# A change to a kernel

A Trainium2 kernel in raw Bass. Each change is traced through the code before it is run; then its result is given, and at the end why.

## The inputs

The reference program's inputs, by name, type and shape:

~~~text
L0_attn_x: float32 [4, 4096, 512]
L0_attn_w_in: float32 [1024, 512]
L0_attn_b_in: float32 [1024]
L0_attn_w_dt: float32 [512, 512]
L0_attn_b_dt: float32 [512]
L0_attn_A_log: float32 [512, 16]
L0_attn_w_B: float32 [16, 512]
L0_attn_b_B: float32 [16]
L0_attn_w_C: float32 [16, 512]
L0_attn_b_C: float32 [16]
L0_attn_D: float32 [512]
L0_attn_w_out: float32 [512, 512]
L0_attn_b_out: float32 [512]
L0_attn_gamma: float32 [512]
L0_attn_beta: float32 [512]
L0_ffn_Win: float32 [512, 64]
L0_ffn_bin_: float32 [64]
L0_ffn_W1: float32 [64, 16]
L0_ffn_b1: float32 [64, 16]
L0_ffn_W2: float32 [64, 16]
L0_ffn_b2: float32 [64]
L0_ffn_Wout: float32 [64, 512]
L0_ffn_bout: float32 [512]
L0_c: float32 [4, 512]
L0_wmod: float32 [512, 3072]
~~~

## The kernel

This version passes the check below. Parts that the changes do not touch are left out, as marked.

~~~python
def build_program(nc, ap, B, L, D, N, M, INNER):
    import concourse.bass as bass
    from concourse import mybir
    from contextlib import ExitStack
    f32 = mybir.dt.float32
    f32r = mybir.dt.float32r
    ALU = mybir.AluOpType
    ACT = mybir.ActivationFunctionType
    T = 128
    P = 128
    KD = D // P
    NB = L // T
    U = 64
    SU = T // U
    UNITS = KD * SU
    G = T // 32
    HN = N // 2
    J = INNER // 2
    EPS = 1e-5
    ctx = ExitStack()
    with ctx:
        def sb(name, shape, dt=f32):
            return ctx.enter_context(nc.sbuf_tensor(name, shape, dt))
        def pb(name, shape):
            return ctx.enter_context(nc.psum_tensor(name, shape, f32))
        def sem(name):
            return ctx.enter_context(nc.semaphore(name))
# ... lines 28 to 64 left out
        dt_t = sb("dt_t", [P, 2, KD, T])
        u_hi = sb("u_hi", [P, D], f32r)
        u_lo = sb("u_lo", [P, D], f32r)
        u_st = sb("u_st", [P, G, D], f32r)
        cb_t = sb("cb_t", [2 * N, T])
        c_st = sb("c_st", [2 * 32, T], f32r)
        b_st = sb("b_st", [P, G, N], f32r)
        b_dg = sb("b_dg", [P, 2, G, N, 32], f32r)
        c_bc = sb("c_bc", [P, 2, N, T])
        decay = sb("decay", [P, KD, SU, N, U])
        dec0 = sb("dec0", [P, 2, SU, N])
        carry = sb("carry", [P, N])
        hs = sb("hs", [P, 4, N, U])
# ... lines 78 to 81 left out
        h2_t = sb("h2_t", [P, KD, T])
        rel = sb("rel", [P, J, T])
        t1 = rel[:, 0:D // T, :].rearrange("p a b -> p (a b)")
        gm = sb("gm", [P, T])
        c_tmp = gm[:, 0:KD * B].rearrange("p (k b) -> p k b", k=KD)
        norm = sb("norm", [P, 3, 10])
        st, mv, lv, rstd = ([norm[:, n, a:z] for n in range(3)] for a, z in ((0, 6), (6, 8), (8, 9), (9, 10)))
        eps = sb("eps", [P, 1])
        idle = sb("idle", [P, 1])
        work = decay[:, :, :, :, :].rearrange("p a b c d -> p (a b c d)")
        wm4 = work[:, 0:KD * 4 * D].rearrange("p (k n) -> p k n", k=KD)
        wmg = work[:, 0:KD * 2 * D].rearrange("p (k n) -> p k n", k=KD)
        row = lambda n: work[:, (2 * KD + n) * D:(2 * KD + n + 1) * D]
        gamma_b, beta_b, wout_b, bout_b, sign, gate_a, gate_b = (row(n) for n in range(7))
        c_rep = row(7).rearrange("p (k n) -> p k n", k=KD)
        b_out = x_res[0:1, 0, :]
        bout_g = sign[64:65]
        b_ps = pb("b_ps", [P, 2, N * U])
        dn = [pb(f"dense{n}", [P, 512]) for n in range(3)]
        pre_ps = dn[2]
        c_bank = [dn[n] for n in (0, 0, 1, 0)]
        small = pb("small", [P, T])
        y_ps = s_ps = small[:, :]
        cb_ps = small[0:2 * N, :]
        bst_ps = small[:, 0:G * N]
        Q = 16
        N_WEIGHTS = 4 + 5 * 2 + 6
        once = """w_loaded b2_loaded wm_loaded wmg_loaded rows_loaded const_zeroed const_masks sel_copied
        neg_done scal_done c_exp c_one c_rcp silu_c mods_ps mods_done c_rep_done gates_ps sign_done gate_done
        bhi_split batch_ready""".split()
        per_block = {
            "SP": dict(ust_loaded=4 * G * Q),
            "Pool": dict(u_done=1, xres_done=1, prod_done=UNITS, tg_done=1, x1_done=1),
            "PE": dict(xt_ps=1, xs_ps=1, v_ps=1, u_ps=1, z_ps=1, cb_made=1, bst_made=1, cbc_ps=4,
                       b_ps_done=UNITS, y_ps_done=KD, ust_free=1, res_ps=1, pre_made=1, x2t_ps=1, s_made=1, g_made=1, out_ps=1),
            "ACT": dict(lv0_done=1, lv1_done=1, lv2_done=1, rstd0_done=1, rstd1_done=1, rstd2_done=1,
                        h_done=KD, ab_done=1, ev_done=1, lnv_done=1, uhi_done=1, ez_done=1, lz_done=1,
                        sig_done=1, cb_done=1, cbc_done=4, dec_done=2 * KD, h2_done=KD, rel_done=J),
            "DVE": dict(st0_done=1, st1_done=1, st2_done=1, mv0_done=1, mv1_done=1, mv2_done=1, xn_done=1,
                        xs_done=1, v_done=1, dt_done=1, ulo_done=1, z_done=1, sz_done=1, chi_done=1,
                        clo_done=1, brep_done=1, bhi_done=1, blo_done=2, bdg_done=1, dec0_done=KD,
                        dec_zeroed=KD, carry_done=UNITS, b_fixed=UNITS, scan_done=UNITS, state_saved=KD,
                        pair_done=KD, yx_done=KD, yz_done=KD, t1_done=1, xn2_done=1, gm_done=1, out_done=1),
        }
        S = {n: sem(n) for n in once + [n for names in per_block.values() for n in names]}
        x_loaded = [sem("x_loaded_even"), sem("x_loaded_odd")]
        stored = [sem("stored_even"), sem("stored_odd")]
        FIRST = 4
        def count_up(eng, name):
            for n, v in per_block[name].items():
                eng.sem_inc(S[n], FIRST * v)
        def x_count(k, p):
            return k * (Q // 2) + (Q - p * (Q // 2))
        def batches(eng, start, part):
            with eng.Fori(0, B) as batch:
                start(batch)
                k = batch * NB + FIRST
                for m, on in ((-2, "e"), (-1, "ef"), (0, "efs"), (1, "efsb")):
                    part(k + m, m % 2, on)
                with eng.Fori(0, (NB - 4) // 2) as pair:
                    for m in (2, 3):
                        part(k + pair * 2 + m, m % 2, "efsbc")
                for m, on in ((-2, "fsbc"), (-1, "sbc"), (0, "bc"), (1, "c")):
                    part(k + (NB + m), m % 2, on)
        blk = ctx.enter_context(nc.Block(no_gpsimd_drain=True))
        @blk.sync
        def _(sp):
            count_up(sp, "SP")
            for n in range(2):
                sp.sem_inc(x_loaded[n], FIRST * Q // 2)
                sp.sem_inc(stored[n], FIRST * Q // 2)
            def load(dst, src):
                sp.dma_start(dst, src).then_inc(S["w_loaded"], Q)
            sp.dma_start(c_t[:, :, :], ap["c_t"]).then_inc(S["c_exp"], Q)
            load(w_in[:, :, :], ap["w_in_t"].rearrange("(k p) n -> p k n", p=P))
            load(w_dt[:, :, :], ap["w_dt_t"].rearrange("(k p) n -> p k n", p=P))
            load(w_out[:, :, :], ap["w_out_t"].rearrange("(k p) n -> p k n", p=P))
            load(w_cb[:, :, :], ap["w_cb_t"].rearrange("(k p) n -> p k n", p=P))
            for h in range(2):
                load(win2[:, :, h * M:(h + 1) * M], ap["Win"].rearrange("(k p) n -> p k n", p=P))
                load(bin2[h * M:(h + 1) * M, :], ap["bin"].rearrange("(p a) -> p a", a=1))
                for dst, src in ((w1, "W1"), (b1, "b1"), (w2, "W2")):
                    load(dst[h * M:(h + 1) * M, :], ap[src][:, h * J:(h + 1) * J])
            load(b_out, ap["b_out"].rearrange("(a n) -> a n", a=1))
            load(b_in[:, :], ap["b_in_c"])
# ... lines 167 to 169 left out
            load(neg_a[:, :, :], ap["A_log_c"])
            sp.wait_ge(S["const_zeroed"], 7)
            sp.dma_start(b2[0:M, :], ap["b2"].rearrange("(p a) -> p a", a=1)).then_inc(S["b2_loaded"], Q)
            sp.wait_ge(S["sel_copied"], 1)
            for n, v in enumerate((0, 1, 3, 4)):
                sp.dma_start(wm4[:, :, n * D:(n + 1) * D],
                             ap["wmod"][:, v * D:(v + 1) * D].rearrange("(k p) n -> p k n", p=P)
                             ).then_inc(S["wm_loaded"], Q)
            sp.wait_ge(S["mods_ps"], 1)
            def load_x(k, p):
                sp.dma_start(x_in[:, p, :], ap["x"][bass.ds((k - FIRST) * T, T), :]).then_inc(x_loaded[p], Q)
            def start(batch):
                k = batch * NB + FIRST
                sp.wait_ge(S["out_done"], k)
                for n, v in enumerate((2, 5)):
                    sp.dma_start(wmg[:, :, n * D:(n + 1) * D],
                                 ap["wmod"][:, v * D:(v + 1) * D].rearrange("(k p) n -> p k n", p=P)
                                 ).then_inc(S["wmg_loaded"], Q)
                for dst, src in ((gamma_b, "gamma"), (beta_b, "beta"), (bout_b, "bout")):
                    sp.dma_start(dst, ap[src].rearrange("(a n) -> a n", a=1).to_broadcast([P, D])
                                 ).then_inc(S["rows_loaded"], Q)
                for h in range(2):
                    sp.dma_start(wout_b[h * M:(h + 1) * M, :], ap["Wout"]).then_inc(S["rows_loaded"], Q)
                load_x(k, 0)
                load_x(k + 1, 1)
            def part(s, p, on):
                f, c, e = s + 1, s - 2, s + 2
                if "c" in on:
                    sp.wait_ge(S["out_done"], c + 1)
                    sp.dma_start(ap["out"][bass.ds((c - FIRST) * T, T), :], x_res[:, p, :]).then_inc(stored[p], Q)
                if "s" in on and "e" in on:
                    sp.wait_ge(S["xres_done"], s + 1)
                    load_x(e, p)
                if "f" in on:
                    sp.wait_ge(S["ust_free"], f + 1)
                    for quad, (src, done) in enumerate(((u_hi, "uhi_done"), (u_hi, "uhi_done"),
                                                        (u_lo, "ulo_done"), (u_lo, "ulo_done"))):
                        sp.wait_ge(S[done], f + 1)
                        for g in range(G):
                            sp.dma_start(u_st[32 * quad:32 * quad + 32, g, :].bitcast(f32),
                                         src[32 * g:32 * g + 32, :].bitcast(f32)).then_inc(S["ust_loaded"], Q)
            batches(sp, start, part)
            for n in range(2):
                sp.wait_ge(stored[n], (B * NB + FIRST) * Q // 2)
        @blk.gpsimd
        def _(gp):
            count_up(gp, "Pool")
            f_sel = work[0:64, 0:N * P].rearrange("p (n c) -> p n c", n=N)
            for t, v in ((ident, 0.0), (mask, 0.0), (sel_b, 0.0), (ones, 1.0), (bias_rows, 0.0), (b2, 0.0)):
                gp.memset(t[:, :].bitcast(f32), v).then_inc(S["const_zeroed"], 1)
            gp.memset(f_sel, 0.0).then_inc(S["const_zeroed"], 1)
            gp.wait_ge(S["const_zeroed"], 7)
            def select(view, base, pattern, n):
                gp.affine_select(out=view, in_=view, compare_op=ALU.not_equal, fill=1.0, base=base,
                                 pattern=pattern, channel_multiplier=1).then_inc(S["const_masks"], 1)
                gp.wait_ge(S["const_masks"], n)
            select(ident[:, :], 0, [[-1, P]], 1)
            for q in range(4):
                select(mask[:, :], -32 * q, [[-1, 32]], 2 + q)
            select(sel_b[:, :], -N, [[-1, N]], 6)
            for q in range(2):
                select(f_sel, -32 * q, [[-1, N], [0, P]], 7 + q)
            def start(batch):
                gp.wait_ge(S["batch_ready"], batch + 1)
            def part(s, p, on):
                f, b, q = s + 1, s - 1, 1 - p
                for u in range(UNITS):
                    j, half = u // SU, u % SU
                    if u == 5 and "f" in on:
                        gp.wait_ge(S["dt_done"], f + 1)
                        gp.wait_ge(S["u_ps"], f)
                        gp.tensor_tensor(u_t[:, :, :], dt_t[:, q, :, :], xs_t[:, q, :, :], ALU.mult
# ... lines 242 to 248 left out
                    if "s" in on:
                        gp.wait_ge(S["scan_done"], s * UNITS + (u + 1))
                        if u == 0:
                            gp.wait_ge(S["cbc_done"], s * 4 + 4)
                        if half == 0:
                            gp.wait_ge(S["y_ps_done"], s * KD + (j - 1))
                        gp.tensor_tensor(pr[:, j % 2, :, half * U:(half + 1) * U], hs[:, u % 4, :, :],
                                         c_bc[:, p, :, half * U:(half + 1) * U], ALU.mult
                                         ).then_inc(S["prod_done"], 1)
                    if u == 3 and "s" in on:
                        gp.wait_ge(x_loaded[p], x_count(s, p))
                        gp.wait_ge(stored[p], x_count(s - 2, p))
                        gp.tensor_tensor(x_res[:, p, :], x_in[:, p, :], shift[:, :], ALU.add
                                         ).then_inc(S["xres_done"], 1)
            batches(gp, start, part)
        @blk.tensor
        def _(pe):
            count_up(pe, "PE")
            mm = nc.tensor.matmul
            pe.wait_ge(S["w_loaded"], Q * N_WEIGHTS)
            pe.wait_ge(S["const_masks"], 8)
            pe.wait_ge(S["silu_c"], 1)
            pe.wait_ge(S["wm_loaded"], Q * 4)
            for m in range(4 * KD):
                for j in range(KD):
                    last = mm(dn[0][:, m * B:(m + 1) * B], wm4[:, j, m * P:(m + 1) * P], c_t[:, j, :],
                              start=(j == 0), stop=(j == KD - 1))
            last.then_inc(S["mods_ps"], 1)
            pe.wait_ge(S["mods_done"], 2)
            def start(batch):
                pe.wait_ge(S["c_rep_done"], batch + 1)
                pe.wait_ge(S["wmg_loaded"], batch * (2 * Q) + 2 * Q)
                pe.wait_ge(S["out_done"], batch * NB + FIRST)
                for n in range(2):
                    for j in range(KD):
                        last = mm(dn[n][:, :], c_rep[:, j, :], wmg[:, j, n * D:(n + 1) * D],
                                  start=(j == 0), stop=(j == KD - 1))
                last.then_inc(S["gates_ps"], 1)
                pe.wait_ge(S["batch_ready"], batch + 1)
            def scan_input(s, p, u):
                j, half = u // SU, u % SU
                if u == 0:
                    pe.wait_ge(S["bdg_done"], s + 1)
                    pe.wait_ge(S["ust_loaded"], s * (4 * G * Q) + 4 * G * Q)
                pe.wait_ge(S["scan_done"], s * UNITS + (u - 1))
                for g in range(2):
                    for h in range(2):
                        bank = b_ps[:, u % 2, h * 512:(h + 1) * 512].rearrange("p (n t) -> p n t", t=U)
                        last = mm(bank[:, :, g * 32:(g + 1) * 32],
                                  u_st[:, 2 * half + g, j * P:(j + 1) * P],
                                  b_dg[:, p, 2 * half + g, h * HN:(h + 1) * HN, :], start=True, stop=True)
                last.then_inc(S["b_ps_done"], 1)
            def sum_states(s, j):
                pe.wait_ge(S["pair_done"], s * KD + (j + 1))
                for n in range(HN):
                    last = mm(y_ps, ident[:, :], pr[:, j % 2, n, :], start=(n == 0),
                              stop=(n == HN - 1))
                last.then_inc(S["y_ps_done"], 1)
            def broadcast_c(f, part4):
                pe.wait_ge(S["clo_done"], f + 1)
                for n in range(4):
                    if part4 == 1 and n == 1:
                        last.then_inc(S["ust_free"], 1)
                    last = mm(c_bank[part4][:, n * T:(n + 1) * T], sel_c[:, 4 * part4 + n, :], c_st[:, :],
                              start=True, stop=True)
                last.then_inc(S["cbc_ps"], 1)
            def transpose4(dst, src, ready):
                for j in range(KD):
                    last = nc.tensor.transpose(dst[:, j * P:(j + 1) * P], src[:, j * P:(j + 1) * P], ident[:, :])
                last.then_inc(ready, 1)
            def project(dst, w, col, src, ready):
                for m in range(KD):
                    for j in range(KD):
                        last = mm(dst[:, m * T:(m + 1) * T], w[:, j, col + m * P:col + (m + 1) * P], src[:, j, :],
                                  start=(j == 0), stop=(j == KD - 1))
                last.then_inc(ready, 1)
            def part(s, p, on):
                f, b, c, q = s + 1, s - 1, s - 2, 1 - p
                small_read = lambda name, v: pe.wait_ge(S[name], v)
                for u in range(UNITS):
                    if u == 0:
                        if "b" in on:
                            pe.wait_ge(S["h2_done"], b * KD)
                            mm(pre_ps[:, :], ones[0:64, :], bias_rows[0:64, :], start=True, stop=False)
                            for j in range(KD):
                                last = mm(pre_ps[:, j * P:(j + 1) * P], h_t[:, q, j, :], ident[:, :], start=False,
                                          stop=False)
                            last.then_inc(S["res_ps"], 1)
                        if "c" in on:
                            if "b" in on:
                                small_read("yx_done", b * KD + 3)
                            pe.wait_ge(S["h2_done"], c * KD + KD)
                            for j in range(KD):
                                last = mm(s_ps, win2[:, j, :], h2_t[:, j, :], start=(j == 0), stop=(j == KD - 1))
                            last.then_inc(S["s_made"], 1)
                        if "f" in on:
                            pe.wait_ge(S["cbc_done"], f * 4)
                            pe.wait_ge(S["xn_done"], f + 1)
                            transpose4(dn[0], xn, S["xt_ps"])
                        if "s" in on:
                            scan_input(s, p, 0)
                            scan_input(s, p, 1)
                    if u == 1:
                        if "s" in on:
                            scan_input(s, p, 2)
                        if "b" in on:
                            small_read("rel_done", b * J)
                            sum_states(b, KD - 1)
                        if "c" in on:
                            if "f" in on:
                                pe.wait_ge(S["h_done"], f * KD + KD)
                            pe.wait_ge(S["rel_done"], c * J + J)
                            for j in range(J):
                                last = mm(dn[0][:, 0:T], w2_dg[:, j, :], rel[:, j, :], start=(j == 0),
                                          stop=(j == J - 1))
                            last.then_inc(S["g_made"], 1)
                    if u == 2:
                        if "s" in on:
                            scan_input(s, p, 3)
                        if "f" in on:
                            pe.wait_ge(S["h_done"], f * KD + KD)
                            if "c" in on:
                                pe.wait_ge(S["gm_done"], c + 1)
                            project(dn[0], w_in, 0, h_t[:, q, :, :], S["xs_ps"])
                        if "c" in on:
                            if "s" in on:
                                pe.wait_ge(S["z_done"], s + 1)
                            pe.wait_ge(S["gm_done"], c + 1)
                            mm(dn[1][:, :], ones[64:P, :], bias_rows[64:P, :], start=True, stop=False)
                            mm(dn[1][:, :], gm[:, :], wout_g[:, :], start=False, stop=True
                               ).then_inc(S["out_ps"], 1)
                    if u == 3:
                        if "f" in on:
                            small_read("yx_done", f * KD - KD)
                            pe.wait_ge(S["xs_done"], f + 1)
                            for j in range(KD):
# ... lines 385 to 387 left out
                        if "s" in on:
                            scan_input(s, p, 4)
                        if "f" in on:
                            project(dn[0], w_dt, 0, xs_t[:, q, :, :], S["v_ps"])
                        if "s" in on:
                            if "f" in on:
                                small_read("cb_done", f + 1)
                            sum_states(s, 0)
                    if u == 4:
                        if "s" in on:
                            scan_input(s, p, 5)
                        if "b" in on:
                            pe.wait_ge(S["yz_done"], b * KD + KD)
# ... lines 401 to 404 left out
                        if "f" in on:
                            if "s" in on:
                                small_read("yx_done", s * KD + 1)
                            pe.wait_ge(S["brep_done"], f + 1)
                            for g in range(G):
# ... lines 410 to 413 left out
                    if u == 5:
                        if "s" in on:
                            scan_input(s, p, 6)
                        if "f" in on:
                            pe.wait_ge(S["v_done"], f + 1)
                            broadcast_c(f, 0)
                            if "c" in on:
                                pe.wait_ge(S["out_done"], c + 1)
                            elif "s" in on:
                                pe.wait_ge(S["z_done"], s + 1)
                            pe.wait_ge(S["u_done"], f + 1)
                            transpose4(dn[1], u_t[:, :, :].rearrange("p a b -> p (a b)"), S["u_ps"])
                        if "s" in on:
                            if "f" in on:
                                small_read("blo_done", f * 2 + 2)
                            sum_states(s, 1)
                    if u == 6:
                        if "s" in on:
                            scan_input(s, p, 7)
                        if "f" in on:
                            for part4, bank_read, v in ((1, "cbc_done", f * 4 + 1), (2, "ulo_done", f + 1),
                                                        (3, "cbc_done", f * 4 + 2)):
                                pe.wait_ge(S[bank_read], v)
                                broadcast_c(f, part4)
                            pe.wait_ge(S["cbc_done"], f * 4 + 3)
                            project(dn[1], w_in, D, h_t[:, q, :, :], S["z_ps"])
                    if u == 7:
                        if "b" in on:
                            pe.wait_ge(S["t1_done"], b + 1)
                            pe.wait_ge(S["xn2_done"], b + 1)
                            transpose4(pre_ps, xn2, S["x2t_ps"])
                        if "s" in on:
                            small_read("yx_done", s * KD + 2)
                            sum_states(s, 2)
            batches(pe, start, part)
        @blk.scalar
        def _(act):
            count_up(act, "ACT")
            A = nc.scalar.activation
            nc.scalar.preload_act_table_set("natural_log_exp_and_others")
            act.wait_ge(S["c_exp"], Q)
            A(c_tmp[:, :, :], c_t[:, :, :], ACT.Exp, scale=-1.0).then_inc(S["c_exp"], 1)
            act.wait_ge(S["w_loaded"], Q * N_WEIGHTS)
            A(neg_a[:, :, :], neg_a[:, :, :], ACT.Exp).then_inc(S["neg_done"], 1)
            def start(batch):
                act.wait_ge(S["scal_done"], 1)
                act.wait_ge(S["batch_ready"], batch + 1)
            def decays(k, p, j, h):
                if h == 0:
                    if j == 0:
                        act.wait_ge(S["dt_done"], k + 1)
                    act.wait_ge(S["scan_done"], k * UNITS + (SU * (j + 1) - UNITS))
                for n in range(h * HN, (h + 1) * HN):
                    last = A(decay[:, j, :, n, :], dt_t[:, p, j, :].rearrange("p (s t) -> p s t", s=SU), ACT.Exp,
                             scale=neg_a[:, j, n:n + 1])
                last.then_inc(S["dec_done"], 1)
            def inv_std(n, k):
                act.wait_ge(S[f"mv{n}_done"], k + 1)
                A(lv[n][:, :], mv[n][:, 1:2], ACT.Ln, bias=eps[:, :]).then_inc(S[f"lv{n}_done"], 1)
                act.wait_ge(S[f"lv{n}_done"], k + 1)
                A(rstd[n][:, :], lv[n][:, :], ACT.Exp, scale=-0.5).then_inc(S[f"rstd{n}_done"], 1)
            def modulate(dst, psum, done, scale, shift_):
                for j in range(KD):
                    A(dst[:, j, :], psum[:, j * T:(j + 1) * T], ACT.Identity, scale=mod[:, scale + j:scale + j + 1],
                      bias=mod[:, shift_ + j:shift_ + j + 1]).then_inc(done, 1)
            def copy_c(f, q, part4):
                act.wait_ge(S["cbc_ps"], f * 4 + (part4 + 1))
                A(c_bc[:, q, 4 * part4:4 * part4 + 4, :], c_bank[part4][:, :].rearrange("p (n t) -> p n t", n=4),
                  ACT.Copy).then_inc(S["cbc_done"], 1)
            def part(s, p, on):
                f, b, c, e, q = s + 1, s - 1, s - 2, s + 2, 1 - p
                for u in range(UNITS):
# ... lines 486 to 493 left out
                            A(rel[:, j, :], s_ps, ACT.Relu, scale=w1[:, j:j + 1], bias=b1[:, j:j + 1]
                              ).then_inc(S["rel_done"], 1)
                    if u == 0 and "f" in on:
                        act.wait_ge(S["xt_ps"], f + 1)
                        act.wait_ge(S["res_ps"], f - 1)
                        modulate(h_t[:, q, :, :], dn[0], S["h_done"], KD, 0)
                    if u == 3 and "f" in on:
                        act.wait_ge(S["cb_made"], f + 1)
                        act.wait_ge(S["brep_done"], f)
                        A(cb_t[:, :], cb_ps, ACT.Identity, bias=b_cb[:, :]).then_inc(S["cb_done"], 1)
                    if u == 2 and "s" in on:
                        act.wait_ge(S["z_done"], s + 1)
                        act.wait_ge(S["dt_done"], s + 1)
                        A(ez[:, :, :], sz_t[:, p, :, :], ACT.Exp, scale=-1.0).then_inc(S["ez_done"], 1)
                        act.wait_ge(S["ez_done"], s + 1)
                        A(ez[:, :, :], ez[:, :, :], ACT.Ln, bias=1.0).then_inc(S["lz_done"], 1)
                        act.wait_ge(S["lz_done"], s + 1)
                        A(ez[:, :, :], ez[:, :, :], ACT.Exp, scale=-1.0).then_inc(S["sig_done"], 1)
                    if u == 4 and "f" in on:
                        act.wait_ge(S["v_done"], f + 1)
                        act.wait_ge(S["sz_done"], f)
                        A(ev[:, :, :], v_t[:, :, :], ACT.Abs).then_inc(S["ab_done"], 1)
                        act.wait_ge(S["ab_done"], f + 1)
                        A(ev[:, :, :], ev[:, :, :], ACT.Exp, scale=-1.0).then_inc(S["ev_done"], 1)
                        act.wait_ge(S["ev_done"], f + 1)
                        A(ev[:, :, :], ev[:, :, :], ACT.Ln, bias=1.0).then_inc(S["lnv_done"], 1)
                    if u == 5 and "b" in on:
                        inv_std(1, b)
                    if u == 5 and "f" in on:
                        act.wait_ge(S["prod_done"], f * UNITS - UNITS)
                        copy_c(f, q, 0)
                        act.wait_ge(S["ust_loaded"], f * (4 * G * Q))
                        act.wait_ge(S["u_ps"], f + 1)
                        A(u_hi[:, :], dn[1][:, :], ACT.Copy).then_inc(S["uhi_done"], 1)
                    if u == 6:
                        if "f" in on:
                            decays(f, q, 0, 0)
                            for part4 in (1, 2, 3):
                                copy_c(f, q, part4)
                        if "b" in on:
                            inv_std(2, b)
                        if "e" in on:
                            inv_std(0, e)
                        if "f" in on:
                            decays(f, q, 0, 1)
                    if u == 7 and "b" in on:
                        act.wait_ge(S["x2t_ps"], b + 1)
                        act.wait_ge(S["s_made"], b)
                        modulate(h2_t, pre_ps, S["h2_done"], 3 * KD, 2 * KD)
                    if u == 7 and "f" in on:
                        decays(f, q, 1, 0)
            batches(act, start, part)
        @blk.vector
        def _(dve):
            count_up(dve, "DVE")
            V = nc.vector
            dve.wait_ge(S["const_masks"], 8)
            V.tensor_copy(sel_c[:, :, :], work[0:64, 0:N * P].rearrange("p (n c) -> p n c", n=N)
                          ).then_inc(S["sel_copied"], 1)
            V.memset(eps[:, :], EPS)
            dve.wait_ge(S["c_exp"], Q + 1)
            V.tensor_scalar(c_tmp[:, :, :], c_tmp[:, :, :], 1.0, None, ALU.add).then_inc(S["c_one"], 1)
            dve.wait_ge(S["c_one"], 1)
# ... lines 557 to 570 left out
            dve.wait_ge(S["mods_ps"], 1)
            for n, plus in enumerate((0.0, 1.0, 0.0, 1.0)):
                last = V.tensor_scalar(mod_all[:, n * KD:(n + 1) * KD, :],
                                       dn[0][:, n * KD * B:(n + 1) * KD * B].rearrange("p (m b) -> p m b", b=B),
                                       plus, None, ALU.add)
            last.then_inc(S["mods_done"], 2)
            def start(batch):
# ... lines 578 to 584 left out
                dve.wait_ge(S["gates_ps"], batch + 1)
                for n, gate in enumerate((gate_a, gate_b)):
                    V.tensor_scalar(sign, dn[n][:, :], 0.0, 2.0, ALU.is_ge, ALU.mult).then_inc(S["sign_done"], 1)
                    dve.wait_ge(S["sign_done"], batch * 6 + (3 * n + 1))
# ... lines 589 to 605 left out
            def set_aside(s, j):
                dve.wait_ge(S["dec_done"], s * (2 * KD) + (2 * j + 2))
                V.tensor_copy(dec0[:, j % 2, :, :], decay[:, j, :, :, 0]).then_inc(S["dec0_done"], 1)
            def zero(s, j):
                dve.wait_ge(S["dec0_done"], s * KD + (j + 1))
                V.memset(decay[:, j, :, :, 0], 0.0).then_inc(S["dec_zeroed"], 1)
            def carry_in(s, u):
                j, half = u // SU, u % SU
                if half == 0:
                    dve.wait_ge(S["dec0_done"], s * KD + (j + 1))
                    dve.wait_ge(S["state_saved"], s * KD + (j + 1 - KD))
                    before = state[:, j, :]
                else:
                    before = hs[:, (u - 1) % 4, :, U - 1]
                    dve.wait_ge(S["scan_done"], s * UNITS + u)
                V.tensor_tensor(carry[:, :], dec0[:, j % 2, half, :], before, ALU.mult).then_inc(S["carry_done"], 1)
            def add_carry(s, u):
                dve.wait_ge(S["carry_done"], s * UNITS + (u + 1))
                dve.wait_ge(S["b_ps_done"], s * UNITS + (u + 1))
                heads = b_ps[:, u % 2, :].rearrange("p (n t) -> p n t", t=U)[:, :, 0]
                V.tensor_tensor(heads, heads, carry[:, :], ALU.add).then_inc(S["b_fixed"], 1)
            def scan(s, u):
                j, half = u // SU, u % SU
                dve.wait_ge(S["b_fixed"], s * UNITS + (u + 1))
                dve.wait_ge(S["dec_zeroed"], s * KD + (j + 1))
                dve.wait_ge(S["prod_done"], s * UNITS + (u - 3))
                V.tensor_tensor_scan(hs[:, u % 4, :, :].rearrange("p n t -> p (n t)"),
                                     decay[:, j, half, :, :].rearrange("p n t -> p (n t)"), b_ps[:, u % 2, :], 0.0,
                                     ALU.mult, ALU.add).then_inc(S["scan_done"], 1)
            def save_state(s, j):
                last = SU * j + SU - 1
                dve.wait_ge(S["scan_done"], s * UNITS + (last + 1))
                V.tensor_copy(state[:, j, :], hs[:, last % 4, :, U - 1]).then_inc(S["state_saved"], 1)
            def add_pairs(s, j):
                dve.wait_ge(S["prod_done"], s * UNITS + SU * (j + 1))
                V.tensor_tensor(pr[:, j % 2, 0:HN, :], pr[:, j % 2, 0:HN, :], pr[:, j % 2, HN:N, :], ALU.add
                                ).then_inc(S["pair_done"], 1)
            def skip_y(s, p, j):
                dve.wait_ge(S["yz_done"], s * KD + j)
                dve.wait_ge(S["y_ps_done"], s * KD + (j + 1))
                V.scalar_tensor_tensor(yx[:, :], xs_t[:, p, j, :], d_skip[:, j:j + 1], y_ps,
                                       ALU.mult, ALU.add).then_inc(S["yx_done"], 1)
            def gate_y(s, p, j):
                dve.wait_ge(S["yx_done"], s * KD + (j + 1))
                V.tensor_tensor(sz_t[:, p, j, :], sz_t[:, p, j, :], yx[:, :], ALU.mult).then_inc(S["yz_done"], 1)
            def moments(n, k, src):
                V.bn_stats(st[n][:, :], src).then_inc(S[f"st{n}_done"], 1)
                dve.wait_ge(S[f"st{n}_done"], k + 1)
                V.memset(idle[:, :], 0.0)
                V.bn_aggr(mv[n][:, :], st[n][:, :]).then_inc(S[f"mv{n}_done"], 1)
            def normalize(n, k, dst, src, done):
                dve.wait_ge(S[f"rstd{n}_done"], k + 1)
                V.tensor_scalar(dst, src, mv[n][:, 0:1], rstd[n][:, :], ALU.subtract, ALU.mult).then_inc(done, 1)
            def bias4(dst, psum, bias, done):
                V.tensor_tensor(dst, psum[:, :].rearrange("p (k t) -> p k t", k=KD),
                                bias.unsqueeze(2).to_broadcast([P, KD, T]), ALU.add).then_inc(done, 1)
            def add_bias(f, q):
                dve.wait_ge(S["v_ps"], f + 1)
                dve.wait_ge(S["u_ps"], f)
                bias4(v_t[:, :, :], dn[0], b_dt[:, :], S["v_done"])
            def split_c(f):
                dve.wait_ge(S["cb_done"], f + 1)
                dve.wait_ge(S["cbc_ps"], f * 4)
                V.tensor_copy(c_st[0:32, :], cb_t[:, :]).then_inc(S["chi_done"], 1)
                dve.wait_ge(S["bst_made"], f)
                V.tensor_copy(b_rep[:, :, :, :],
                              cb_t[:, :].rearrange("p (g o t) -> p g o t", g=G, o=1
                                                   ).to_broadcast([2 * N, G, 4, 32])
                              ).then_inc(S["brep_done"], 1)
                dve.wait_ge(S["chi_done"], f + 1)
                V.tensor_tensor(c_st[32:64, :], cb_t[:, :], c_st[0:32, :].bitcast(f32), ALU.subtract
                                ).then_inc(S["clo_done"], 1)
            def softplus(f, q):
                dve.wait_ge(S["lnv_done"], f + 1)
                V.scalar_tensor_tensor(dt_t[:, q, :, :].rearrange("p k t -> p (k t)"),
                                       v_t[:, :, :].rearrange("p k t -> p (k t)"), 0.0,
                                       ev[:, :, :].rearrange("p k t -> p (k t)"), ALU.max, ALU.add
                                       ).then_inc(S["dt_done"], 1)
            def split_b(f):
                dve.wait_ge(S["bst_made"], f + 1)
                dve.wait_ge(S["bdg_done"], f)
                src = bst_ps.rearrange("p (g n) -> p g n", g=G)
                V.tensor_copy(b_st[:, :, :], src).then_inc(S["bhi_done"], 1)
                dve.wait_ge(S["bhi_done"], f + 1)
                for quad in (1, 3):
                    rows = slice(32 * quad, 32 * quad + 32)
                    V.tensor_tensor(b_st[rows, :, :], src[rows], b_st[rows, :, :].bitcast(f32),
                                    ALU.subtract).then_inc(S["blo_done"], 1)
            def spread_b(f, q):
                dve.wait_ge(S["blo_done"], f * 2 + 2)
                for g in range(G):
                    last = V.tensor_tensor(
                        b_dg[:, q, g, :, :], mask[:, :].unsqueeze(1).to_broadcast([P, N, 32]),
                        b_st[:, g, :].bitcast(f32).unsqueeze(2).to_broadcast([P, N, 32]), ALU.mult)
                last.then_inc(S["bdg_done"], 1)
            def part(s, p, on):
# ... lines 702 to 705 left out
                if "s" in on:
# ... lines 707 to 709 left out
                    add_carry(s, 0)
                    scan(s, 0)
                if "b" in on:
                    add_pairs(b, KD - 1)
                if "s" in on:
                    carry_in(s, 1)
                    set_aside(s, 1)
                    add_carry(s, 1)
                    zero(s, 1)
                    scan(s, 1)
                if "s" in on:
                    carry_in(s, 2)
                    save_state(s, 0)
                    add_carry(s, 2)
                    scan(s, 2)
                if "b" in on:
                    skip_y(b, q, 3)
                if "c" in on:
                    dve.wait_ge(S["g_made"], c + 1)
                    dve.wait_ge(S["out_ps"], c)
                    V.tensor_scalar(gm[:, :], dn[0][:, 0:T], b2[:, :], None, ALU.add).then_inc(S["gm_done"], 1)
                if "b" in on:
                    gate_y(b, q, 3)
                if "s" in on:
                    carry_in(s, 3)
                    set_aside(s, 2)
                    add_carry(s, 3)
                    zero(s, 2)
                    scan(s, 3)
                    add_pairs(s, 0)
                if "f" in on:
                    dve.wait_ge(S["xs_ps"], f + 1)
                    bias4(xs_t[:, q, :, :], dn[0], b_in[:, 0:KD], S["xs_done"])
                if "c" in on:
                    dve.wait_ge(S["out_ps"], c + 1)
                    V.tensor_tensor(x_res[:, p, :], x_res[:, p, :], dn[1][:, :], ALU.add
                                    ).then_inc(S["out_done"], 1)
                if "s" in on:
                    dve.wait_ge(S["sig_done"], s + 1)
                    V.tensor_tensor(sz_t[:, p, :, :], sz_t[:, p, :, :], ez[:, :, :], ALU.mult
                                    ).then_inc(S["sz_done"], 1)
                    carry_in(s, 4)
                    save_state(s, 1)
                    add_carry(s, 4)
                if "f" in on:
                    dve.wait_ge(S["v_ps"], f + 1)
                    dve.wait_ge(S["u_ps"], f)
                    bias4(v_t[:, :, :], dn[0], b_dt[:, :], S["v_done"])
                if "s" in on:
                    scan(s, 4)
                if "f" in on:
                    split_c(f)
                if "s" in on:
                    skip_y(s, p, 0)
                    add_pairs(s, 1)
                    dve.wait_ge(S["sz_done"], s + 1)
                    gate_y(s, p, 0)
                if "f" in on:
                    softplus(f, q)
                if "b" in on:
                    dve.wait_ge(S["pre_made"], b + 1)
                    moments(1, b, pre_ps[:, :])
                if "f" in on:
                    split_b(f)
                if "s" in on:
                    carry_in(s, 5)
                    set_aside(s, 3)
                    add_carry(s, 5)
                    zero(s, 3)
                if "b" in on:
                    dve.wait_ge(S["g_made"], b)
                    normalize(1, b, t1, pre_ps[:, :], S["t1_done"])
                if "s" in on:
                    scan(s, 5)
                if "f" in on:
                    dve.wait_ge(S["uhi_done"], f + 1)
                    V.tensor_tensor(u_lo[:, :], dn[1][:, :], u_hi[:, :].bitcast(f32), ALU.subtract
                                    ).then_inc(S["ulo_done"], 1)
                if "s" in on:
                    carry_in(s, 6)
                    skip_y(s, p, 1)
                    save_state(s, 2)
                    add_carry(s, 6)
                    gate_y(s, p, 1)
                    scan(s, 6)
                if "b" in on:
                    dve.wait_ge(S["x1_done"], b + 1)
# ... lines 797 to 803 left out
                if "s" in on:
                    add_pairs(s, 2)
                if "s" in on:
                    carry_in(s, 7)
# ... lines 808 to 814 left out
                if "s" in on:
                    skip_y(s, p, 2)
                    scan(s, 7)
                    gate_y(s, p, 2)
                    save_state(s, 3)
            batches(dve, start, part)
def kernel(L0_attn_x, L0_attn_w_in, L0_attn_b_in, L0_attn_w_dt, L0_attn_b_dt, L0_attn_A_log, L0_attn_w_B,
# ... lines 822 to 828 left out
    B, L, D = L0_attn_x.shape
    N = L0_attn_A_log.shape[1]
    M, INNER = L0_ffn_W1.shape
    P = 128
# ... lines 833 to 848 left out
    ap = {n: nc.dram_tensor(f"in_{n}", v.shape, mybir.dt.from_np(v.dtype), kind="ExternalInput").ap()
          for n, v in arrays.items()}
    ap["out"] = nc.dram_tensor("out_dram", (B * L, D), mybir.dt.float32, kind="ExternalOutput").ap()
# ... lines 852 to 855 left out
~~~

## The check

Each version is built for the chip and then run in the instruction-level simulator with its race detector on. The run must end, and the outputs must be finite and agree with the reference within bounds. A version can fail by a data race, a semaphore race, a deadlock, NaN or inf, wrong values, a read of memory that it has not written, or a refusal by the build. The simulator fills memory that was never written with NaN and refuses most reads of bytes that still belong to an earlier tile.

## Change 1, to the kernel above

~~~diff
--- before.py
+++ after.py
@@ -110,7 +110,7 @@
         neg_done scal_done c_exp c_one c_rcp silu_c mods_ps mods_done c_rep_done gates_ps sign_done gate_done
         bhi_split batch_ready""".split()
         per_block = {
-            "SP": dict(ust_loaded=4 * G * Q),
+            "SP": dict(ust_loaded_0=2 * G * Q, ust_loaded_1=2 * G * Q),
             "Pool": dict(u_done=1, xres_done=1, prod_done=UNITS, tg_done=1, x1_done=1),
             "PE": dict(xt_ps=1, xs_ps=1, v_ps=1, u_ps=1, z_ps=1, cb_made=1, bst_made=1, cbc_ps=4,
                        b_ps_done=UNITS, y_ps_done=KD, ust_free=1, res_ps=1, pre_made=1, x2t_ps=1, s_made=1, g_made=1, out_ps=1),
@@ -202,12 +202,15 @@
                     load_x(e, p)
                 if "f" in on:
                     sp.wait_ge(S["ust_free"], f + 1)
-                    for quad, (src, done) in enumerate(((u_hi, "uhi_done"), (u_hi, "uhi_done"),
-                                                        (u_lo, "ulo_done"), (u_lo, "ulo_done"))):
-                        sp.wait_ge(S[done], f + 1)
-                        for g in range(G):
-                            sp.dma_start(u_st[32 * quad:32 * quad + 32, g, :].bitcast(f32),
-                                         src[32 * g:32 * g + 32, :].bitcast(f32)).then_inc(S["ust_loaded"], Q)
+                    for half in range(SU):
+                        for quad, (src, done) in enumerate(((u_hi, "uhi_done"), (u_hi, "uhi_done"),
+                                                            (u_lo, "ulo_done"), (u_lo, "ulo_done"))):
+                            if half == 0:
+                                sp.wait_ge(S[done], f + 1)
+                            for g in range(half * G // SU, (half + 1) * G // SU):
+                                sp.dma_start(u_st[32 * quad:32 * quad + 32, g, :].bitcast(f32),
+                                             src[32 * g:32 * g + 32, :].bitcast(f32)
+                                             ).then_inc(S[f"ust_loaded_{half}"], Q)
             batches(sp, start, part)
             for n in range(2):
                 sp.wait_ge(stored[n], (B * NB + FIRST) * Q // 2)
@@ -289,7 +292,8 @@
                 j, half = u // SU, u % SU
                 if u == 0:
                     pe.wait_ge(S["bdg_done"], s + 1)
-                    pe.wait_ge(S["ust_loaded"], s * (4 * G * Q) + 4 * G * Q)
+                if u < SU:
+                    pe.wait_ge(S[f"ust_loaded_{half}"], s * (2 * G * Q) + 2 * G * Q)
                 pe.wait_ge(S["scan_done"], s * UNITS + (u - 1))
                 for g in range(2):
                     for h in range(2):
@@ -347,9 +351,9 @@
                             transpose4(dn[0], xn, S["xt_ps"])
                         if "s" in on:
                             scan_input(s, p, 0)
+                    if u == 1:
+                        if "s" in on:
                             scan_input(s, p, 1)
-                    if u == 1:
-                        if "s" in on:
                             scan_input(s, p, 2)
                         if "b" in on:
                             small_read("rel_done", b * J)
@@ -522,7 +526,7 @@
                     if u == 5 and "f" in on:
                         act.wait_ge(S["prod_done"], f * UNITS - UNITS)
                         copy_c(f, q, 0)
-                        act.wait_ge(S["ust_loaded"], f * (4 * G * Q))
+                        act.wait_ge(S["ust_loaded_1"], f * (2 * G * Q))
                         act.wait_ge(S["u_ps"], f + 1)
                         A(u_hi[:, :], dn[1][:, :], ACT.Copy).then_inc(S["uhi_done"], 1)
                     if u == 6:
@@ -751,17 +755,16 @@
                     carry_in(s, 4)
                     save_state(s, 1)
                     add_carry(s, 4)
+                    scan(s, 4)
+                    add_pairs(s, 1)
                 if "f" in on:
                     dve.wait_ge(S["v_ps"], f + 1)
                     dve.wait_ge(S["u_ps"], f)
                     bias4(v_t[:, :, :], dn[0], b_dt[:, :], S["v_done"])
-                if "s" in on:
-                    scan(s, 4)
                 if "f" in on:
                     split_c(f)
                 if "s" in on:
                     skip_y(s, p, 0)
-                    add_pairs(s, 1)
                     dve.wait_ge(S["sz_done"], s + 1)
                     gate_y(s, p, 0)
                 if "f" in on:
~~~

### Trace

1. Hunks in order.
- `per_block["SP"]`: `ust_loaded` becomes `ust_loaded_0` and `ust_loaded_1`, `2 * G * Q` each.
- SP `part`: a `half` loop goes outside `quad`; it touches `u_st`, `u_hi`, `u_lo`, and the done waits happen only at half 0.
- PE `scan_input`: a wait per half for `u < SU`.
- PE `part`: `scan_input(s, p, 1)` moves from `u == 0` to `u == 1`.
- ACT: the wait before `u_hi` becomes `ust_loaded_1` at `f * (2 * G * Q)`.
- DVE: `scan(s, 4)` and `add_pairs(s, 1)` move ahead of `bias4(v_t...)`, `split_c(f)` and `skip_y(s, p, 0)`; this touches `hs`, `decay`, `b_ps`, `pr`, `scan_done`, `pair_done`.

2. Counts of the new semaphores. G=4, SU=2, Q=16. Per block and half there are 4 quads times 2 groups, so 8 DMAs, 8*16=128=`2 * G * Q`. `count_up` gives 4*128=512. For the first block s=4, PE waits for 4*128+128=640, which is 512 plus one block's loads. Block 5 waits for 768. The last follows the same rule. Semaphore total: 22 once, 75 per block, 4 for x and stores, so 101, below the 256 on the core, of which some are reserved. No printed line still names `S["ust_loaded"]`.

3. Do the halves cover what PE reads? Half 0 loads g=0,1 and half 1 loads g=2,3. `scan_input` reads `u_st[:, 2 * half + g, ...]`, so u=0 reads groups 0,1 after `ust_loaded_0`, and u=1 reads 2,3 after `ust_loaded_1`. Units 2 to 7 come later on the same queue. Every source row is written before its load, because SP passes `uhi_done` and `ulo_done` at half 0 and issues half 1 afterwards.

4. Can new loads overwrite `u_st` early? SP still waits `ust_free` >= f+1, which rides on the first matmul of `broadcast_c(f, 1)`, behind `scan_input(s, p, 7)` on PE. Matmuls complete in program order, so the reads are over.

5. Can ACT overwrite `u_hi` while half-0 loads of the previous block still read it? `ust_loaded_1` counts only the half-1 loads. ACT also waits `S["u_ps"]` >= f+1. PE gives that at u=5 of part s=f-1, after its own wait at u=0 for `ust_loaded_0` >= s*128+128 = f*128. For the first f of a batch, block f-1's `scan_input` ran in an earlier part, and for f=4 nothing was loaded. `u_lo` is written after `uhi_done` f+1 and inherits this order.

6. Could different increments meet one wait? Block f's loads begin only after `ust_free` f+1 and `uhi_done` f+1. The former follows PE's waits for block s, the latter ACT's wait. Each threshold is the full sum of everything issued so far on that semaphore.

7. The `scan_input(s, p, 1)` move: at `u == 0` the call was the last action, and at `u == 1` it is now the first. PE's instruction order is identical, so DVE's `add_carry(s, 1)` meets the same order.

8. Moved `scan(s, 4)`. It waits `b_fixed` s*8+5 (from `add_carry(s, 4)` just before), `dec_zeroed` s*4+3 (`zero(s, 2)`, before) and `prod_done` s*8+1. It overwrites `hs[:, 0]`, whose Pool reader is product 0 and whose DVE reader is `carry_in(s, 1)`, already awaited through `carry_done`. PE's `scan_input(s, p, 4)` stands before `project(... "v_ps")` and needs only `xs_done` f+1, already issued by DVE. No cycle appears there.

9. Moved `add_pairs(s, 1)`: does it hang? It waits `prod_done` s*8+4. Pool products 2 and 3 need `scan_done` up to s*8+4 and `y_ps_done` s*4+0, both supplied before. The printed Pool wait on `dt_done` is at u=5. Lines 242-248 are left out; no wait seen there depends on `v_done` or `yx_done`. Nothing printed forms a cycle.

10. What did the old place of `add_pairs(s, 1)` give others? It stood after `skip_y(s, p, 0)`, so `pair_done` s*4+2 came after that read of `y_ps`. Now it comes before. The consumer is PE `sum_states(s, 1)`: `pe.wait_ge(S["pair_done"], s * KD + (j + 1))`, then `mm(y_ps, ...)` with start at n=0. Is there another wait on `yx_done` s*4+1 ahead of it?

11. With "f" on, yes. At u=4 PE has `small_read("yx_done", s * KD + 1)` under "f" and "s", and at u=5 `blo_done` f*2+2. The `y_ps` bytes are safe in the parts "efs", "efsb", "efsbc" and "fsbc".

12. Now the batch's `"sbc"` part, s=k+NB-1, "f" off. Take k=4 and call s=R. PE:
- u=3: `scan_input(R,4)`, then `sum_states(R,0)`, which gives `y_ps_done` 4R+1. The `cb_done` read is skipped.
- u=4: `scan_input(R,5)` needs `scan_done` 8R+4; the "b" branch waits `yz_done` for b in full. Lines 401-404 in that branch are left out. The `yx_done` read is skipped, being under "f".
- u=5: `scan_input(R,6)` needs `scan_done` 8R+5, now given by the early `scan(R, 4)`. The `blo_done` read is skipped. `sum_states(R,1)` waits only `pair_done` 4R+2.

13. DVE in the same part: `add_carry(4)`, `scan(R,4)`, `add_pairs(R,1)` with the increment to 4R+2, then, as "f" is off, directly `skip_y(R, p, 0)`, which reads `y_ps` after `y_ps_done` 4R+1 and only then gives `yx_done` 4R+1. Nothing makes PE wait for it. Once 4R+2 stands, PE writes `small[:, :]` for j=1 while DVE reads the same bytes for j=0. The later `small_read("yx_done", s * KD + 2)` at u=7 is too late.

14. Could Pool or ACT close it indirectly? Pool product 4 waits `y_ps_done` 4R+1, and `add_pairs(R,1)` waits only products up to 3. ACT gives PE nothing on `yx_done` in these units. The access is same bank and same quadrants; the Trainium skill's PSUM page says a TensorE write and a VectorE read there at once is a collision, and to guard by bank and quadrant.

15. Other effects: `skip_y(s, p, 1)` to `sum_states(s, 2)` keeps its explicit `yx_done` s*4+2 wait. `pr[:, 1]` is refilled only after `y_ps_done` s*4+2 (Pool j=3).

16. Weighing. The semaphore split, the loads and the PE move hold. The one fault found is the unordered pair of `sum_states(s, 1)` writing `y_ps` and `skip_y(s, p, 0)` reading it in the part without "f", which exists in every batch. No printed line orders them, and the two run back to back, so a real overlap is likely. Values could suffer too, but the race detector should meet the access first. The forecast is a data race on the `small` bank at the last block of the first batch.

Verdict before the run: it fails with a data race (chance of passing: 5 in 100).

### Result

The version failed with a data race.

~~~text
PsumBankConflict: PSUM bank conflict (core 0): PE WRITE(small) and the earlier DVE READ(small) both use PSUM bank 7, partitions 0-31, and nothing orders them: the earlier instruction is DVE instruction #2492 and engine PE is only synchronized with DVE instructions through #2491.
Prior Instruction I-5121 : DVE TensorScalarPtr wait:S[y_ps_done]>=R[DVE_tmp_5011] out=[dt.float32@yx_set:[[128, 128], [1, 128]]] in=[dt.float32@xs_t_set+512:[[1024, 128], [1, 128]], dt.float32@d_skip_col_set:[[4, 128], [1, 1]], dt.float32@small_set:[[128, 128], [1, 128]]] op0=AluOpType.mult reverse0=False op1=AluOpType.add reverse1=False apply_transpose=False is_tensor_scalar_addr=False is_scalar_tensor_tensor=True is_tensor_tensor_scan=False negate_second_output=False  update:S[yx_done]++1
Current Instruction I-2491 :  PE Matmult wait:S[pair_done]>=R[PE_tmp_2336] out=[dt.float32@small_set:[[128, 128], [1, 128]]] in=[dt.float32@pr_set+2048:[[4096, 128], [1, 128]], dt.float32@ident_set:[[128, 128], [1, 128]]] start_tensor_calc=True stop_tensor_calc=False tile_size=(128, 128) tile_position=(0, 0) 
~~~

## Trying a fix

Steps 12 and 13 found it. I-5121 is `skip_y(s, p, 0)`: `xs_t_set+512` gives p=1, j=0. I-2491, from `pr_set+2048`, is the first matmul of `sum_states(s, 1)`. DVE #2492 is that read; PE is synchronized only through #2491, evidently `add_pairs(s, 1)`.

~~~diff
--- before.py
+++ after.py
@@ -431,4 +431,6 @@
                             if "f" in on:
                                 small_read("blo_done", f * 2 + 2)
+                            else:
+                                small_read("yx_done", s * KD + 1)
                             sum_states(s, 1)
                     if u == 6:
~~~

Without "f", PE now waits for the j=0 read of `small` before it writes j=1; with "f", the `yx_done` wait at u=4 already does this. No cycle follows: `skip_y(s, p, 0)` needs `y_ps_done` at s*4+1, given at u=3, and `add_pairs(s, 1)` needs products through 3. The split loads counted out. Lines left out, or a fault after the first batch, are the remaining risk. Chance of passing: 93 in 100.

The patched version passed the check.

The run confirms that ordering the j=0 read before the j=1 write clears the message and that the whole version then passes; it was not run on a chip. The patch cures the fault and adds a wait only in "sbc", the part with "s" and without "f". All of the change stays; the only overlap given up is the unsafe one. No other printed `sum_states` call lacks such order.

## Why change 1 failed

The rule is that accesses by two engines to one PSUM bank and quadrant, here a TensorE write and a VectorE read, must be ordered; it comes from the message and the Trainium skill's PSUM page. Before the change, DVE's order, `skip_y(s, p, 0)` and then `add_pairs(s, 1)`, let `pair_done` imply the finished read. That page reports error 1004 and wrong reads on silicon, so the failing version could meet either on a chip.

The trace in hindsight. The forecast was right, and steps 12 and 13 decided it. Step 8 is false where it says "needs only `xs_done` f+1". `scan_input(s, p, 4)` also waits `scan_done` 8s+3, and `small_read("yx_done", f * KD - KD)`, which is 4s, stands before the project; both come earlier on DVE, so its conclusion survives. The count of 101 semaphores and the load sums of 128 hold on recount. Step 9 met left-out Pool lines and step 12 left-out PE lines. The pass of the patched version, which retains the load split and the moved calls, agrees with the conclusions of steps 2 to 9, but only as a whole and only in the simulator; it does not test each step.

To carry over. When a producer's increment is moved ahead of another access on its engine, list the consumers that relied on it to imply that access, and check them in every conditional variant of the loop body, including the drain part where a guarded wait disappears.
